# A change to a kernel

A Trainium2 kernel in Tile for eight cores. Each change is traced through the code before it is run; then its result is given, and at the end why.

## The inputs

From the reference program:

~~~python
kernel_name = 'mk_prb_d1_jaxref_r8_ab6775'
_drawn_inputs = setup_float32
def setup_float32(seed: int=0):
    np.random.seed(seed)
    _w = jnp.asarray
    def _L0_attn_setup():
        import jax, jax.numpy as jnp
        import numpy as np
        NUM_HEADS = 16
        PAD_ID = 0.0
        key = jax.random.key(0)
        ks = jax.random.split(key, 9)
        B, T, C = (2, 256, 128)
        x = jax.random.normal(ks[0], (B, T, C), dtype=jnp.float32)
        lim = (6.0 / (C + C)) ** 0.5
        def w(k):
            return jax.random.uniform(k, (C, C), dtype=jnp.float32, minval=-lim, maxval=lim)
        def b(k):
            return jax.random.uniform(k, (C,), dtype=jnp.float32)
        return {'x': x, 'wq_w': w(ks[1]), 'wq_b': b(ks[2]), 'wk_w': w(ks[3]), 'wk_b': b(ks[4]), 'wv_w': w(ks[5]), 'wv_b': b(ks[6]), 'wo_w': w(ks[7]), 'wo_b': b(ks[8])}
    _L0_attn_in = _L0_attn_setup()
    def _L0_ffn_setup():
        import jax, jax.numpy as jnp
        import numpy as np
        N_EXP = 8
        TOP_K = 2
        CAPACITY_FACTOR = 1.25
        key = jax.random.key(0)
        ks = jax.random.split(key, 5)
        B, T, D = (4, 128, 128)
        H = 4 * D
        E = N_EXP
        x = jax.random.normal(ks[0], (B, T, D), jnp.float32)
        gate_w = jax.random.normal(ks[1], (D, E), jnp.float32) * 0.02
        c_fc = jax.random.normal(ks[2], (E, D, H), jnp.float32) * 0.02
        fc_bias = jnp.zeros((E, 1, H), jnp.float32)
        c_proj = jax.random.normal(ks[3], (E, H, D), jnp.float32) * 0.02
        proj_bias = jnp.zeros((E, 1, D), jnp.float32)
        return dict(x=x, gate_w=gate_w, c_fc=c_fc, fc_bias=fc_bias, c_proj=c_proj, proj_bias=proj_bias)
    _L0_ffn_in = _L0_ffn_setup()
    _d = {'L0_attn_x': _L0_attn_in['x'], 'L0_attn_wq_w': _L0_attn_in['wq_w'], 'L0_attn_wq_b': _L0_attn_in['wq_b'], 'L0_attn_wk_w': _L0_attn_in['wk_w'], 'L0_attn_wk_b': _L0_attn_in['wk_b'], 'L0_attn_wv_w': _L0_attn_in['wv_w'], 'L0_attn_wv_b': _L0_attn_in['wv_b'], 'L0_attn_wo_w': _L0_attn_in['wo_w'], 'L0_attn_wo_b': _L0_attn_in['wo_b'], 'L0_ffn_gate_w': _L0_ffn_in['gate_w'], 'L0_ffn_c_fc': _L0_ffn_in['c_fc'], 'L0_ffn_fc_bias': _L0_ffn_in['fc_bias'], 'L0_ffn_c_proj': _L0_ffn_in['c_proj'], 'L0_ffn_proj_bias': _L0_ffn_in['proj_bias']}
    _x0 = _d['L0_attn_x']
    _d['L0_attn_x'] = jax.random.normal(jax.random.fold_in(jax.random.key(0), 1), (8, 512, 128), dtype=_x0.dtype)
    del _x0
    return _d
def setup_float32(seed=0):
    import zlib
    import numpy as np
    out = dict(_drawn_inputs(seed))
    spreads = {'L0_ffn_fc_bias': (0.0, 0.625), 'L0_ffn_proj_bias': (0.0, 0.1)}
    factors = {'L0_attn_wk_b': 8.0}
    for name, (base, spread) in spreads.items():
        noise = np.random.default_rng([zlib.crc32(name.encode()), seed]).standard_normal(out[name].shape)
        drawn = base * np.exp(spread * noise) if base else spread * noise
        out[name] = jnp.asarray(drawn.astype(out[name].dtype))
    for name, factor in factors.items():
        out[name] = (out[name] * factor).astype(out[name].dtype)
    return out
def setup_inputs():
    return {k: jnp.asarray(v).astype(jnp.bfloat16) for k, v in setup_float32(0).items()}
~~~

## The kernel

This version passes the check below.

~~~python
from contextlib import ExitStack
import numpy as np
import concourse.bass as bass
import concourse.tile as tile
from concourse import mybir
from concourse.libnrt import (
    PhysicalAddress,
    get_dma_mask_from_physical,
    logical_to_physical_core_id,
)
F32 = mybir.dt.float32
BF = mybir.dt.bfloat16
U32 = mybir.dt.uint32
ALU = mybir.AluOpType
ACTF = mybir.ActivationFunctionType
AX = mybir.AxisListType
ET = mybir.EngineType
GROUPS = [list(range(8))]
ALL = ("core_a", "core_b", "hbm")
C0 = 192
HC = C0 // 2
NS = 8 * C0
def input_shard_spec():
    return {"L0_attn_x": (ALL, None, None)}
def b3(ap, shape, pat, **kw):
    return ap.rearrange(pat, **kw).to_broadcast(shape)
def kernel(tc, ins, outs):
    nc = tc.nc
    x = ins["L0_attn_x"]
    out = outs[0]
    CAP = 1280.0
    SCALE = 8 ** -0.5
    V_ = nc.vector
    G_ = nc.gpsimd
    A_ = nc.scalar
    T_ = nc.tensor
    lt = np.zeros((8, 8), np.float32)
    for p in range(8):
        lt[p, :p] = 1.0
    lt_dram = nc.inline_tensor(lt, name="lt_tab")
    xgd = nc.dram_tensor("xgd", [NS + 1024, 128], BF)
    yd = nc.dram_tensor("yd", [NS, 128], BF)
    with (
        tc.sbuf_pool(name="const", bufs=1) as cp,
        tc.sbuf_pool(name="work", bufs=1) as wp,
        tc.sbuf_pool(name="pp", bufs=4) as pp,
        tc.psum_pool(name="psS", bufs=2) as psS,
        tc.psum_pool(name="psV", bufs=2) as psV,
        tc.psum_pool(name="psM", bufs=2) as psM,
        tc.manual_schedule(),
        ExitStack() as stack,
    ):
        Y = wp.tile([HC, 16, 128], BF, name="Y")
        Yg = wp.tile([128, 2, 4, 128], BF, name="Yg")
        xgT = wp.tile([128, 16, HC], BF, name="xgT")
        fin = [wp.tile([128, 256], BF, name=f"fin{h}") for h in range(2)]
        acc = wp.tile([128, 4, 128], F32, name="acc")
        NG = 18
        units = [("x", n) for n in range(NG)] + [("g", e) for e in range(8)] + [("x", n) for n in range(NG, 32)]
        live = {}
        pvs = {}
        def pre_unit(u):
            if u >= len(units):
                return
            kind, n = units[u]
            S = psS.tile([128, 4, 256], F32, name="S", tag="S")
            live[u] = [S, None]
            if kind == "x":
                j, g, kt = n // 8, n % 8 // 4, n % 4
                for i in range(2):
                    q = QH[j][g][:, 4 * i:4 * i + 4, :]
                    T_.matmul(S[:, 2 * i:2 * i + 2, :].rearrange("p a b -> p (a b)"),
                              lhsT=kT[g][:, 128 * kt:128 * (kt + 1)], rhs=q, start=True, stop=True)
            else:
                for t in range(4):
                    T_.matmul(S[:, t, 0:C0], lhsT=W1[:, n, t:512:4], rhs=xgT[:, 2 * n:2 * n + 2, :],
                              start=True, stop=True)
        def act_unit(u):
            kind, n = units[u]
            S = live[u][0]
            if kind == "x":
                P = pp.tile([128, 8, 128], BF, name="P", tag="P")
                A_.activation(P[:].rearrange("p h q -> p (h q)"), S[:].rearrange("p a b -> p (a b)"), ACTF.Exp, scale=SCALE)
            else:
                P = pp.tile([128, 4, C0], BF, name="H", tag="H")
                A_.activation(P[:], S[:, :, 0:C0], ACTF.Gelu)
            live[u][1] = P
        def post_unit(u):
            kind, n = units[u]
            P = live.pop(u)[1]
            if kind == "x":
                j, g, kt = n // 8, n % 8 // 4, n % 4
                if n % 8 == 0:
                    pvs[j] = psV.tile([128, 16, 9], F32, name="pv", tag="pv")
                for i in range(8):
                    h = 8 * g + i
                    T_.matmul(pvs[j][:, h, :], lhsT=P[:, i, :], rhs=V[:, kt, h, :],
                              start=(n % 8 == 0 and i == 0), stop=(kt == 3), skip_group_check=True)
            else:
                if n % 2 == 0:
                    pvs["y"] = psM.tile([HC, 4, 128], F32, name="y", tag="m")
                y = pvs["y"]
                for hf in range(2):
                    for t in range(4):
                        T_.matmul(y[:, 2 * (n % 2) + hf, :], lhsT=P[:, t, HC * hf:HC * (hf + 1)], rhs=W2[:, n, t, :],
                                  start=(t == 0), stop=(t == 3))
                if n % 2 == 1:
                    e2 = n // 2
                    V_.tensor_tensor(Y[:, 4 * e2:4 * e2 + 4, :].rearrange("p (e f) d -> p e f d", f=2),
                                     y[:].rearrange("p (e f) d -> p e f d", f=2),
                                     b3(pb[:, 2 * e2:2 * e2 + 2, :], [HC, 2, 2, 128], "p e (o d) -> p e o d", o=1), op=ALU.add)
                    nc.sync.dma_start(out=yd[4 * HC * e2:4 * HC * (e2 + 1), :].rearrange("(c p) d -> p c d", p=HC),
                                      in_=Y[:, 4 * e2:4 * e2 + 4, :])
        ot = {}
        def fin1(j):
            pv = pvs[j]
            rec = wp.tile([128, 16], F32, name=f"rec{j}")
            V_.reciprocal(rec[:], pv[:, :, 8])
            o = wp.tile([128, 16, 8], BF, name=f"o{j}")
            V_.tensor_tensor(o[:], pv[:, :, 0:8], b3(rec[:], [128, 16, 8], "p (h o) -> p h o", o=1), op=ALU.mult)
            ot[j] = o
        def fin2(j):
            pso = psM.tile([128, 128], BF, name="pso", tag="m")
            T_.transpose(pso[:], ot[j][:].rearrange("p h d -> p (h d)"), ident[:])
            oT = wp.tile([128, 128], BF, name=f"oT{j}")
            V_.tensor_scalar(oT[:], pso[:], colsT[:, 1:2], None, op0=ALU.add)
            ot[j] = oT
        def fin3(j, last):
            psa = psM.tile([128, 128], F32, name="psa", tag="m")
            T_.matmul(psa[:], lhsT=ot[j][:], rhs=WT[:, 3, :], start=True, stop=True)
            o_ = fin[j // 2][:, 128 * (j % 2):128 * (j % 2 + 1)] if last else acc[:, j, :]
            V_.tensor_tensor(o_, acc[:, j, :], psa[:], op=ALU.add)
        eps = cp.tile([128, 1], F32, name="eps")
        V_.memset(eps[:], 1e-5)
        ones = cp.tile([128, 128], BF, name="ones")
        V_.memset(ones[:], 1.0)
        scr = cp.tile([128, 1], F32, name="scr")
        A_.activation(scr[:], eps[:], ACTF.Exp)
        kT = [wp.tile([128, 512], BF, name=f"kT{s}") for s in range(2)]
        V_.memset(kT[0][64:128, :], 1.0)
        V_.memset(kT[1][0:64, :], 1.0)
        ones1 = cp.tile([1, 128], F32, name="ones1")
        V_.memset(ones1[:], 1.0)
        ident = cp.tile([128, 128], BF, name="ident")
        G_.memset(ident[:], 0.0)
        G_.affine_select(out=ident[:], in_=ident[:], compare_op=ALU.not_equal, fill=1.0, base=0,
                         pattern=[[-1, 128]], channel_multiplier=1)
        hm = cp.tile([128, 16], F32, name="hm")
        G_.memset(hm[:], 1.0)
        G_.affine_select(out=hm[:], in_=hm[:], compare_op=ALU.is_ge, fill=0.0, base=0,
                         pattern=[[-8, 16]], channel_multiplier=1)
        G_.affine_select(out=hm[:], in_=hm[:], compare_op=ALU.is_ge, fill=0.0, base=7,
                         pattern=[[8, 16]], channel_multiplier=-1)
        hx = [cp.tile([128, 8, 128], BF, name=f"hx{g}") for g in range(2)]
        for g in range(2):
            G_.tensor_copy(hx[g][:], b3(hm[:, 8 * g:8 * g + 8], [128, 8, 128], "p (h o) -> p h o", o=1))
        X = cp.tile([128, 4, 128], BF, name="X")
        nc.sync.dma_start(out=X[:], in_=x[:, :, :].rearrange("a (p j) c -> p (a j) c", j=4))
        W4 = [cp.tile([128, 128], BF, name=f"W4{i}") for i in range(4)]
        colb = cp.tile([128, 2], BF, name="colb")
        gw = cp.tile([128, 8], BF, name="gw")
        nc.sync.dma_start(out=W4[0][:], in_=ins["L0_attn_wq_w"][:, :])
        nc.sync.dma_start(out=W4[1][:], in_=ins["L0_attn_wk_w"][:, :])
        nc.sync.dma_start(out=colb[:, 0:1], in_=ins["L0_attn_wq_b"][:].rearrange("(c o) -> c o", o=1))
        nc.sync.dma_start(out=W4[2][:], in_=ins["L0_attn_wv_w"][:, :])
        nc.sync.dma_start(out=gw[:], in_=ins["L0_ffn_gate_w"][:, :])
        nc.sync.dma_start(out=W4[3][:], in_=ins["L0_attn_wo_w"][:, :])
        nc.sync.dma_start(out=colb[:, 1:2], in_=ins["L0_attn_wv_b"][:].rearrange("(c o) -> c o", o=1))
        W1 = cp.tile([128, 8, 512], BF, name="W1")
        nc.sync.dma_start(out=W1[:], in_=ins["L0_ffn_c_fc"][:, :, :].rearrange("e d h -> d e h"))
        pst = psV.tile([128, 2, 4, 128], BF, name="pst", tag="pv")
        pK = psV.tile([128, 384], F32, name="pK", tag="pv")
        psw = psM.tile([128, 4, 128], BF, name="psw", tag="m")
        pA = psM.tile([128, 296], F32, name="pA", tag="m")
        st = wp.tile([128, 4, 6], F32, name="st")
        mv = wp.tile([128, 4, 2], F32, name="mv")
        rstd = wp.tile([128, 4], F32, name="rstd")
        ve = wp.tile([128, 4], F32, name="ve")
        nhalf = cp.tile([128, 4], F32, name="nhalf")
        V_.memset(nhalf[:], -0.5)
        xn = wp.tile([128, 4, 128], BF, name="xn")
        xT = wp.tile([128, 512], BF, name="xT")
        xnT = wp.tile([128, 512], BF, name="xnT")
        qT = wp.tile([128, 512], BF, name="qT")
        colsT = cp.tile([128, 2], F32, name="colsT")
        WT = cp.tile([128, 4, 128], BF, name="WT")
        QH = [[wp.tile([128, 8, 128], BF, name=f"QH{a}{g}") for g in range(2)] for a in range(4)]
        S48 = [128, 4, 8]
        S248 = [128, 2, 4, 8]
        pre = wp.tile(S248, F32, name="pre")
        w = psS.tile([128, 512], F32, name="w", tag="S")
        def warmup(n):
            for _ in range(n):
                T_.matmul(w[:, 0:128], lhsT=ones[:], rhs=ones[:], start=True, stop=True)
        def norm(j):
            V_.tensor_scalar(xn[:, j, :], X[:, j, :], mv[:, j, 0:1], rstd[:, j:j + 1],
                             op0=ALU.subtract, op1=ALU.mult)
            T_.transpose(pst[:, 1, j, :], xn[:, j, :], ident[:])
        def qmask(j, g, lo=0, hi=8):
            V_.tensor_tensor(QH[j][g][:, lo:hi, :], b3(qT[:, 128 * j:128 * (j + 1)], [128, hi - lo, 128], "p (o q) -> p o q", o=1),
                             hx[g][:, lo:hi, :], op=ALU.mult)
        def rs(lo, hi):
            G_.tensor_scalar(ve[:, lo:hi], mv[:, lo:hi, 1], 1e-5, None, op0=ALU.add)
            G_.tensor_tensor(rstd[:, lo:hi], ve[:, lo:hi], nhalf[:, lo:hi], op=ALU.pow)
        warmup(17)
        for j in range(4):
            T_.transpose(pst[:, 0, j, :], X[:, j, :], ident[:])
        for i in range(2):
            T_.transpose(psw[:, i, :], W4[i][:], ident[:])
        warmup(4)
        V_.bn_stats(st[:, 0, :], X[:, 0, :])
        V_.bn_aggr(mv[:, 0, :], st[:, 0, :])
        rs(0, 1)
        A_.copy(WT[:, 0:2, :], psw[:, 0:2, :])
        V_.bn_stats(st[:, 1, :], X[:, 1, :])
        V_.bn_stats(st[:, 2, :], X[:, 2, :])
        norm(0)
        V_.bn_stats(st[:, 3, :], X[:, 3, :])
        for j in range(1, 4):
            V_.bn_aggr(mv[:, j, :], st[:, j, :])
        rs(1, 4)
        T_.transpose(psw[:, 2, :], W4[2][:], ident[:])
        warmup(2)
        V_.tensor_copy(colsT[:, 0:1], colb[:, 0:1])
        V_.tensor_copy(xnT[:, 0:128], pst[:, 1, 0, :])
        for i in range(2):
            T_.matmul(pA[:, 128 * i:128 * (i + 1)], lhsT=WT[:, i, :], rhs=xnT[:, 0:128], start=True, stop=True)
        warmup(3)
        A_.activation(qT[:, 0:128], pA[:, 0:128], ACTF.Identity, bias=colsT[:, 0:1], scale=1.0)
        A_.copy(kT[0][0:64, 0:128], pA[0:64, 128:256])
        A_.copy(kT[1][64:128, 0:128], pA[64:128, 128:256])
        V_.memset(pre[:, :, 0, :], 0.0)
        for j in range(1, 4):
            norm(j)
        warmup(4)
        qmask(0, 0, 0, 4)
        qmask(0, 0, 4, 8)
        A_.copy(xnT[:, 128:512], pst[:, 1, 1:4, :].rearrange("p a b -> p (a b)"))
        A_.copy(xT[:], pst[:, 0, :, :].rearrange("p a b -> p (a b)"))
        pre_unit(0)
        T_.matmul(pK[:], lhsT=WT[:, 1, :], rhs=xnT[:, 128:512], start=True, stop=True)
        V_.tensor_copy(kT[0][0:64, 128:512], pK[0:64, :])
        A_.copy(WT[:, 2, :], psw[:, 2, :])
        psg = pA[:, 256:296].rearrange("p (j e) -> p j e", e=8)
        for j in range(4):
            T_.matmul(psg[:, j, :], lhsT=xT[:, 128 * j:128 * (j + 1)], rhs=gw[:], start=True, stop=True)
        T_.matmul(psg[:, 4, :], lhsT=ones[:], rhs=gw[:], start=True, stop=True)
        T_.transpose(psw[:, 3, :], W4[3][:], ident[:])
        pre_unit(1)
        lg = wp.tile([128, 4, 8], F32, name="lg")
        km = wp.tile([128, 4], F32, name="km")
        V = wp.tile([128, 4, 16, 9], BF, name="V")
        V_.tensor_copy(lg[:], psg[:, 4:5, :].to_broadcast(S48))
        V_.tensor_tensor(km[:], X[:, :, 0], mv[:, :, 0], op=ALU.not_equal)
        V_.tensor_tensor(lg[:], lg[:], mv[:, :, 0:1].to_broadcast(S48), op=ALU.mult)
        V_.tensor_copy(V[:, :, :, 8], b3(km[:], [128, 4, 16], "p (j o) -> p j o", o=1))
        V_.tensor_tensor(lg[:], psg[:, 0:4, :], lg[:], op=ALU.subtract)
        V_.tensor_copy(WT[:, 3, :], psw[:, 3, :])
        psv = psM.tile([128, 4, 128], F32, name="psv", tag="m")
        for j in range(4):
            T_.matmul(psv[:, j, :], lhsT=xnT[:, 128 * j:128 * (j + 1)], rhs=WT[:, 2, :], start=True, stop=True)
        V_.tensor_copy(kT[1][64:128, 128:512], pK[64:128, :])
        def vcols(j):
            V_.tensor_scalar(V[:, j, :, 0:8], psv[:, j, :].rearrange("p (h d) -> p h d", d=8),
                             km[:, j:j + 1], None, op0=ALU.mult)
        psq = psM.tile([128, 384], F32, name="psq", tag="m")
        T_.matmul(psq[:], lhsT=WT[:, 0, :], rhs=xnT[:, 128:512], start=True, stop=True)
        upper = cp.tile([128, 128], BF, name="upper")
        G_.affine_select(out=upper[:], in_=ones[:], compare_op=ALU.is_gt, fill=0.0, base=0,
                         pattern=[[1, 128]], channel_multiplier=-1)
        iota8 = cp.tile([128, 8], F32, name="iota8")
        G_.iota(iota8[:], pattern=[[1, 8]], base=0, channel_multiplier=0, allow_small_or_imprecise_dtypes=True)
        eoff = cp.tile([128, 8], F32, name="eoff")
        G_.iota(eoff[:], pattern=[[C0, 8]], base=0, channel_multiplier=0, allow_small_or_imprecise_dtypes=True)
        trash = cp.tile([128, 2, 4], F32, name="trash")
        G_.iota(trash[:], pattern=[[512, 2], [128, 4]], base=NS, channel_multiplier=1, allow_small_or_imprecise_dtypes=True)
        Z = cp.tile([HC, 16, 128], BF, name="Z")
        G_.memset(Z[:], 0.0)
        nc.sync.dma_start(out=xgd[0:NS, :].rearrange("(c p) d -> p c d", p=HC), in_=Z[:])
        W1b = cp.tile([128, 8, 512], BF, name="W1b")
        nc.sync.dma_start(out=W1b[:], in_=ins["L0_ffn_c_fc"][:, 127:128, :].rearrange("e o h -> o e h").broadcast_to([128, 8, 512]))
        bo = cp.tile([128, 128], BF, name="bo")
        nc.sync.dma_start(out=bo[:], in_=ins["L0_attn_wo_b"][:].rearrange("(o c) -> o c", o=1).broadcast_to([128, 128]))
        W2 = cp.tile([128, 8, 4, 128], BF, name="W2")
        nc.sync.dma_start(out=W2[:], in_=ins["L0_ffn_c_proj"][:, :, :].rearrange("e (p t) d -> p e t d", t=4))
        pb = cp.tile([HC, 8, 128], BF, name="pb")
        nc.sync.dma_start(out=pb[:], in_=ins["L0_ffn_proj_bias"][:, :, :].rearrange("e o d -> o e d").broadcast_to([HC, 8, 128]))
        pid = nc.sync.partition_id()
        ltm = cp.tile([128, 8], F32, name="ltm")
        nc.sync.dma_start(out=ltm[:], in_=lt_dram[bass.ds(pid, 1), :].broadcast_to([128, 8]))
        m8 = wp.tile([128, 4, 8], F32, name="m8")
        i8 = wp.tile([128, 4, 8], U32, name="i8")
        i8f = wp.tile([128, 2, 4], F32, name="i8f")
        oh = wp.tile(S248, F32, name="oh")
        tot = wp.tile([128, 2, 8], BF, name="tot")
        lower = wp.tile([128, 2, 8], F32, name="lower")
        mine = wp.tile([1, 16], F32, name="mine")
        slot = wp.tile([128, 2, 4], F32, name="slot")
        vk = wp.tile([128, 2, 4], F32, name="vk")
        sidx = wp.tile([128, 2, 4], U32, name="sidx")
        gidx = wp.tile([128, 2, 4], U32, name="gidx")
        xs = wp.tile([128, 4, 128], BF, name="xs")
        XG = wp.tile([HC, 16, 128], BF, name="XG")
        every = wp.tile([1, 8, 16], F32, name="every")
        outbuf = [cp.tile([128, 8, 256], BF, name=f"outbuf{h}") for h in range(2)]
        dl = wp.tile([128, 4], F32, name="dl")
        ed = wp.tile([128, 4], F32, name="ed")
        wk = wp.tile([128, 2, 4], F32, name="wk")
        wf = wp.tile([128, 2, 4], F32, name="wf")
        G_.tensor_copy(xs[:], xn[:])
        G_.memset(xs[:, :, 127:128], 1.0)
        for h in range(2):
            G_.memset(outbuf[h][:], 0.0)
        def route_a():
            for j in range(4):
                V_.max(m8[:, j, :], lg[:, j, :])
            vcols(0)
            for j in range(4):
                V_.max_index(i8[:, j, :], m8[:, j, :], lg[:, j, :])
            vcols(1)
            V_.tensor_copy(i8f[:].rearrange("p k j -> p j k"), i8[:, :, 0:2])
            vcols(2)
            V_.tensor_tensor(oh[:], b3(iota8[:], S248, "p (a b e) -> p a b e", a=1, b=1),
                             b3(i8f[:], S248, "p k (j o) -> p k j o", o=1), op=ALU.is_equal)
            vcols(3)
            V_.tensor_copy(pre[:, :, 1, :], oh[:, :, 0, :])
            V_.tensor_tensor(pre[:, :, 2, :], oh[:, :, 0, :], oh[:, :, 1, :], op=ALU.add)
            qmask(0, 1, 0, 4)
            V_.tensor_tensor(pre[:, :, 3, :], pre[:, :, 2, :], oh[:, :, 2, :], op=ALU.add)
            qmask(0, 1, 4, 8)
            V_.tensor_tensor(tot[:], pre[:, :, 3, :], oh[:, :, 3, :], op=ALU.add)
            V_.tensor_scalar(qT[:, 128:512], psq[:], colsT[:, 0:1], None, op0=ALU.add)
        def route_b():
            psc = psM.tile([128, 2, 16], F32, name="psc", tag="m")
            T_.matmul(psc[:, 0, :], lhsT=upper[:], rhs=tot[:].rearrange("p k e -> p (k e)"), start=True, stop=True)
            T_.matmul(psc[:, 1, :], lhsT=ones[:], rhs=tot[:].rearrange("p k e -> p (k e)"), start=True, stop=True)
            V_.tensor_copy(lower[:], psc[:, 0, :].rearrange("p (k e) -> p k e", k=2))
            V_.tensor_copy(mine[:], psc[0:1, 1, :])
            V_.tensor_tensor(pre[:], pre[:], b3(lower[:], S248, "p k (o e) -> p k o e", o=1), op=ALU.add)
            qmask(1, 0, 0, 2)
            a48 = wp.tile(S48, F32, name="a48")
            V_.tensor_tensor(a48[:], pre[:, 0], pre[:, 1], op=ALU.add)
            qmask(1, 0, 2, 4)
            tmp2 = wp.tile(S248, F32, name="tmp2")
            V_.tensor_tensor(tmp2[:], oh[:], b3(a48[:], S248, "p (o j) e -> p o j e", o=1), op=ALU.mult)
            qmask(1, 0, 4, 6)
            V_.tensor_reduce(vk[:], tmp2[:], axis=AX.X, op=ALU.add)
            qmask(1, 0, 6, 8)
            V_.scalar_tensor_tensor(slot[:], i8f[:], float(C0), vk[:], op0=ALU.mult, op1=ALU.add)
            V_.tensor_scalar(vk[:], vk[:], float(C0), None, op0=ALU.is_lt)
            sd = wp.tile([128, 2, 4], F32, name="sd")
            V_.tensor_tensor(sd[:], slot[:], trash[:], op=ALU.subtract)
            V_.tensor_tensor(sd[:], sd[:], vk[:], op=ALU.mult)
            V_.tensor_tensor(sidx[:], sd[:], trash[:], op=ALU.add)
            V_.tensor_tensor(gidx[:], slot[:], vk[:], op=ALU.mult)
            sent = []
            for k in range(2):
                for j in range(4):
                    i_ = G_.indirect_dma_start(xgd[:, :], bass.IndirectOffsetOnAxis(sidx[:, k, j:j + 1], 0),
                                               xs[:, j, :], None)
                    for o_ in sent:
                        tc.declare_no_dep(i_.ins, o_.ins, reason="every pick has a row of its own")
                    sent.append(i_)
        def w1_bias():
            V_.tensor_tensor(W1[:], W1[:], W1b[:], op=ALU.subtract)
            nc.sync.dma_start(out=W1[127:128, :, :], in_=ins["L0_ffn_fc_bias"][:, :, :].rearrange("e o h -> o e h"))
            nc.sync.dma_start(out=XG[:], in_=xgd[0:NS, :].rearrange("(c p) d -> p c d", p=HC))
        def exchange(cc):
            inc = cc.remote_dma_broadcast_einops(every[:], mine[:], remote_sem=cc.sems[2], repeat="R p f -> S p R f")
            cc.wait_inc(cc.sems[2], inc, acquire=[every[:]])
            G_.tensor_tensor(acc[:], X[:], b3(bo[:], [128, 4, 128], "p (o c) -> p o c", o=1), op=ALU.add)
        def weights_a():
            V_.tensor_tensor(dl[:], m8[:, :, 1], m8[:, :, 0], op=ALU.subtract)
            V_.tensor_tensor(dl[:], dl[:], rstd[:], op=ALU.mult)
            A_.activation(ed[:], dl[:], ACTF.Exp)
        def weights_b():
            V_.tensor_scalar(wk[:, 1, :], ed[:], 1.0, None, op0=ALU.add)
            V_.reciprocal(wk[:, 0, :], wk[:, 1, :])
            V_.tensor_tensor(wk[:, 1, :], wk[:, 0, :], ed[:], op=ALU.mult)
            pse = psM.tile([128, 8, 16], F32, name="pse", tag="m")
            T_.matmul(pse[:].rearrange("p r e -> p (r e)"), lhsT=ones1[:], rhs=every[:].rearrange("p r e -> p (r e)"),
                      start=True, stop=True)
            cnt = wp.tile([128, 8, 16], F32, name="cnt")
            V_.tensor_tensor(cnt[:], pse[:], b3(ltm[:], [128, 8, 16], "p (r o) -> p r o", o=1), op=ALU.mult)
            base = wp.tile([128, 2, 8], F32, name="base")
            V_.tensor_reduce(base[:].rearrange("p k e -> p (k e)"), cnt[:].rearrange("p r e -> p e r"), axis=AX.X, op=ALU.add)
            tot1 = wp.tile([128, 8], F32, name="tot1")
            V_.tensor_reduce(tot1[:], pse[:, :, 0:8].rearrange("p r e -> p e r"), axis=AX.X, op=ALU.add)
            V_.tensor_tensor(base[:, 1, :], base[:, 1, :], tot1[:], op=ALU.add)
            V_.tensor_tensor(pre[:], pre[:], b3(base[:], S248, "p k (o e) -> p k o e", o=1), op=ALU.add)
            keep = wp.tile(S248, F32, name="keep")
            V_.tensor_scalar(keep[:], pre[:], CAP, None, op0=ALU.is_lt)
            V_.tensor_tensor(keep[:], keep[:], oh[:], op=ALU.mult)
            V_.tensor_reduce(wf[:], keep[:], axis=AX.X, op=ALU.add)
            V_.tensor_tensor(wf[:], wf[:], wk[:], op=ALU.mult)
            V_.tensor_tensor(wf[:], wf[:], vk[:], op=ALU.mult)
        def moe_in(hh):
            ps = psM.tile([128, 8, HC], BF, name=f"psxg{hh}", tag="m")
            for c in range(8):
                T_.transpose(ps[:, c, :], XG[:, 8 * hh + c, :], ident[0:HC, 0:HC])
            V_.tensor_copy(xgT[:, 8 * hh:8 * hh + 8, :], ps[:])
        def gather():
            for j in range(4):
                for k in range(2):
                    G_.indirect_dma_start(Yg[:, k, j, :], None, yd[:, :],
                                          bass.IndirectOffsetOnAxis(gidx[:, k, j:j + 1], 0))
        def combine(j, last):
            V_.scalar_tensor_tensor(acc[:, j, :], Yg[:, 0, j, :], wf[:, 0, j:j + 1], acc[:, j, :], op0=ALU.mult, op1=ALU.add)
            o_ = fin[j // 2][:, 128 * (j % 2):128 * (j % 2 + 1)] if last else acc[:, j, :]
            V_.scalar_tensor_tensor(o_, Yg[:, 1, j, :], wf[:, 1, j:j + 1], acc[:, j, :], op0=ALU.mult, op1=ALU.add)
        def ship(h):
            for arm in tc.SwitchCoreId([ET.Pool], n=256):
                r = arm.logical % 8
                src = logical_to_physical_core_id(arm.logical, arm.node_id_4, trn_type="TRN2")
                dst = logical_to_physical_core_id(arm.logical - r, arm.node_id_4, trn_type="TRN2")
                pa = PhysicalAddress.from_phys(dst)
                cc.remote_dma(outbuf[h][:, r, :], fin[h][:], remote_sem=cc.sems[h], pid=pa.pnc,
                              routing_id=arm.pa.rid, dma_engine_mask=get_dma_mask_from_physical(src, dst))
                if r == 0:
                    n = 0
                    for rr in range(8):
                        s2 = logical_to_physical_core_id(arm.logical + rr, arm.node_id_4, trn_type="TRN2")
                        n += bin(get_dma_mask_from_physical(s2, dst)).count("1")
                    cc.wait_inc(cc.sems[h], n, acquire=[outbuf[h][:]])
            ov = out[:, :, :].rearrange("r (p q) c -> p r (q c)", p=128)
            nc.sync.dma_start(out=ov[:, :, 256 * h:256 * (h + 1)], in_=outbuf[h][:])
        route_a()
        cc = stack.enter_context(tc.collective(replica_groups=GROUPS, sems=3,
                                               shared_outs=[every[:], outbuf[0][:], outbuf[1][:]]))
        xu = {n: u for u, (k, n) in enumerate(units) if k == "x"}
        gu = {n: u for u, (k, n) in enumerate(units) if k == "g"}
        hooks = {}
        def at(u, f, *a):
            hooks.setdefault(u, []).append((f, a))
        at(2, route_b)
        at(2, lambda: V_.tensor_copy(colsT[:, 1:2], colb[:, 1:2]))
        at(5, lambda: w1_bias())
        at(7, qmask, 1, 1)
        at(8, weights_a)
        at(9, exchange, cc)
        at(11, qmask, 2, 0)
        at(14, qmask, 2, 1)
        at(17, qmask, 3, 0)
        at(17, qmask, 3, 1)
        for j in range(4):
            at(xu[8 * j + 7], fin1, j)
            if j < 3:
                at(xu[8 * j + 7] + 1, fin2, j)
                at(xu[8 * j + 7] + 2, fin3, j, False)
        at(gu[0] - 4, moe_in, 0)
        at(gu[0] - 3, moe_in, 1)
        at(gu[0] - 3, weights_b)
        at(gu[7], gather)
        for u in range(len(units)):
            act_unit(u)
            pre_unit(u + 2)
            post_unit(u)
            for f, a_ in hooks.get(u, []):
                f(*a_)
        for j in range(2):
            combine(j, True)
        ship(0)
        combine(2, True)
        combine(3, False)
        fin2(3)
        fin3(3, True)
        ship(1)
~~~

## The check

Each version is built for the chip and then run in the instruction-level simulator with its race detector on. The run must end, and the outputs must be finite and agree with the reference within bounds. A version can fail by a data race, a semaphore race, a deadlock, NaN or inf, wrong values, a read of memory that it has not written, or a refusal by the build. The simulator fills memory that was never written with NaN and refuses most reads of bytes that still belong to an earlier tile. Tile gives a tile its slot at its first write; tiles of one tag take their slots in the order in which the code first writes them, while other ready work may be reordered; a deadlock over slots is found when the kernel is built. The race detector takes semaphore waits and drains, with what follows from them, as order. Queue order serves between TensorE's matmuls and transposes, except in the row-tile case below; on another engine it does not order a compute instruction's write after an earlier compute instruction's read, whatever the distance. It also counts as data races, when nothing orders them, two engines on one PSUM bank and 32-partition quadrant, reads included; two matmuls from different row tiles of one tiling mode into one bank and quadrant; and two Pool instructions in which different Q7 cores both read or both write the same 16 partitions, the cores being counted from each operand's start partition. A wait on an engine's compute instruction covers its earlier compute instructions. Most reads of SBUF or PSUM bytes last written under another tensor's name are refused, padding included.

## Change 1, to the kernel above

~~~diff
--- before.py
+++ after.py
@@ -11,6 +11,7 @@
 F32 = mybir.dt.float32
 BF = mybir.dt.bfloat16
 U32 = mybir.dt.uint32
+F16 = mybir.dt.float16
 ALU = mybir.AluOpType
 ACTF = mybir.ActivationFunctionType
 AX = mybir.AxisListType
@@ -38,7 +39,6 @@
     for p in range(8):
         lt[p, :p] = 1.0
     lt_dram = nc.inline_tensor(lt, name="lt_tab")
-    xgd = nc.dram_tensor("xgd", [NS + 1024, 128], BF)
     yd = nc.dram_tensor("yd", [NS, 128], BF)
     with (
         tc.sbuf_pool(name="const", bufs=1) as cp,
@@ -52,10 +52,10 @@
     ):
         Y = wp.tile([HC, 16, 128], BF, name="Y")
         Yg = wp.tile([128, 2, 4, 128], BF, name="Yg")
-        xgT = wp.tile([128, 16, HC], BF, name="xgT")
+        xgT = wp.tile([128, NS], BF, name="xgT")
         fin = [wp.tile([128, 256], BF, name=f"fin{h}") for h in range(2)]
         acc = wp.tile([128, 4, 128], F32, name="acc")
-        NG = 18
+        NG = 12
         units = [("x", n) for n in range(NG)] + [("g", e) for e in range(8)] + [("x", n) for n in range(NG, 32)]
         live = {}
         pvs = {}
@@ -73,7 +73,7 @@
                               lhsT=kT[g][:, 128 * kt:128 * (kt + 1)], rhs=q, start=True, stop=True)
             else:
                 for t in range(4):
-                    T_.matmul(S[:, t, 0:C0], lhsT=W1[:, n, t:512:4], rhs=xgT[:, 2 * n:2 * n + 2, :],
+                    T_.matmul(S[:, t, 0:C0], lhsT=W1[:, n, t:512:4], rhs=xgT[:, C0 * n:C0 * (n + 1)],
                               start=True, stop=True)
         def act_unit(u):
             kind, n = units[u]
@@ -135,7 +135,7 @@
         ones = cp.tile([128, 128], BF, name="ones")
         V_.memset(ones[:], 1.0)
         scr = cp.tile([128, 1], F32, name="scr")
-        A_.activation(scr[:], eps[:], ACTF.Exp)
+        A_.activation(scr[:], eps[:], ACTF.Sqrt)
         kT = [wp.tile([128, 512], BF, name=f"kT{s}") for s in range(2)]
         V_.memset(kT[0][64:128, :], 1.0)
         V_.memset(kT[1][0:64, :], 1.0)
@@ -152,8 +152,9 @@
         G_.affine_select(out=hm[:], in_=hm[:], compare_op=ALU.is_ge, fill=0.0, base=7,
                          pattern=[[8, 16]], channel_multiplier=-1)
         hx = [cp.tile([128, 8, 128], BF, name=f"hx{g}") for g in range(2)]
-        for g in range(2):
+        def hxfill(g):
             G_.tensor_copy(hx[g][:], b3(hm[:, 8 * g:8 * g + 8], [128, 8, 128], "p (h o) -> p h o", o=1))
+        hxfill(0)
         X = cp.tile([128, 4, 128], BF, name="X")
         nc.sync.dma_start(out=X[:], in_=x[:, :, :].rearrange("a (p j) c -> p (a j) c", j=4))
         W4 = [cp.tile([128, 128], BF, name=f"W4{i}") for i in range(4)]
@@ -167,7 +168,13 @@
         nc.sync.dma_start(out=W4[3][:], in_=ins["L0_attn_wo_w"][:, :])
         nc.sync.dma_start(out=colb[:, 1:2], in_=ins["L0_attn_wv_b"][:].rearrange("(c o) -> c o", o=1))
         W1 = cp.tile([128, 8, 512], BF, name="W1")
-        nc.sync.dma_start(out=W1[:], in_=ins["L0_ffn_c_fc"][:, :, :].rearrange("e d h -> d e h"))
+        W1b = cp.tile([128, 8, 512], BF, name="W1b")
+        nc.sync.dma_start(out=W1[127:128, :, :], in_=ins["L0_ffn_fc_bias"][:, :, :].rearrange("e o h -> o e h"))
+        for h in range(2):
+            sl = slice(4 * h, 4 * h + 4)
+            nc.sync.dma_start(out=W1[0:127, sl, :], in_=ins["L0_ffn_c_fc"][sl, 0:127, :].rearrange("e d h -> d e h"))
+            nc.sync.dma_start(out=W1b[0:127, sl, :],
+                              in_=ins["L0_ffn_c_fc"][sl, 127:128, :].rearrange("e o h -> o e h").broadcast_to([127, 4, 512]))
         pst = psV.tile([128, 2, 4, 128], BF, name="pst", tag="pv")
         pK = psV.tile([128, 384], F32, name="pK", tag="pv")
         psw = psM.tile([128, 4, 128], BF, name="psw", tag="m")
@@ -210,15 +217,18 @@
         warmup(4)
         V_.bn_stats(st[:, 0, :], X[:, 0, :])
         V_.bn_aggr(mv[:, 0, :], st[:, 0, :])
-        rs(0, 1)
-        A_.copy(WT[:, 0:2, :], psw[:, 0:2, :])
+        A_.activation(ve[:, 0:1], mv[:, 0, 1:2], ACTF.Sqrt, bias=eps[:], scale=1.0)
+        A_.activation(scr[:], ve[:, 0:1], ACTF.Exp, scale=0.0)
         V_.bn_stats(st[:, 1, :], X[:, 1, :])
         V_.bn_stats(st[:, 2, :], X[:, 2, :])
+        V_.reciprocal(rstd[:, 0:1], ve[:, 0:1])
         norm(0)
+        V_.tensor_copy(WT[:, 0:2, :], psw[:, 0:2, :])
         V_.bn_stats(st[:, 3, :], X[:, 3, :])
         for j in range(1, 4):
             V_.bn_aggr(mv[:, j, :], st[:, j, :])
         rs(1, 4)
+        hxfill(1)
         T_.transpose(psw[:, 2, :], W4[2][:], ident[:])
         warmup(2)
         V_.tensor_copy(colsT[:, 0:1], colb[:, 0:1])
@@ -270,15 +280,8 @@
                          pattern=[[1, 128]], channel_multiplier=-1)
         iota8 = cp.tile([128, 8], F32, name="iota8")
         G_.iota(iota8[:], pattern=[[1, 8]], base=0, channel_multiplier=0, allow_small_or_imprecise_dtypes=True)
-        eoff = cp.tile([128, 8], F32, name="eoff")
-        G_.iota(eoff[:], pattern=[[C0, 8]], base=0, channel_multiplier=0, allow_small_or_imprecise_dtypes=True)
-        trash = cp.tile([128, 2, 4], F32, name="trash")
-        G_.iota(trash[:], pattern=[[512, 2], [128, 4]], base=NS, channel_multiplier=1, allow_small_or_imprecise_dtypes=True)
-        Z = cp.tile([HC, 16, 128], BF, name="Z")
-        G_.memset(Z[:], 0.0)
-        nc.sync.dma_start(out=xgd[0:NS, :].rearrange("(c p) d -> p c d", p=HC), in_=Z[:])
-        W1b = cp.tile([128, 8, 512], BF, name="W1b")
-        nc.sync.dma_start(out=W1b[:], in_=ins["L0_ffn_c_fc"][:, 127:128, :].rearrange("e o h -> o e h").broadcast_to([128, 8, 512]))
+        rowno = cp.tile([128, C0], F16, name="rowno")
+        G_.iota(rowno[:], pattern=[[1, C0]], base=1, channel_multiplier=0, allow_small_or_imprecise_dtypes=True)
         bo = cp.tile([128, 128], BF, name="bo")
         nc.sync.dma_start(out=bo[:], in_=ins["L0_attn_wo_b"][:].rearrange("(o c) -> o c", o=1).broadcast_to([128, 128]))
         W2 = cp.tile([128, 8, 4, 128], BF, name="W2")
@@ -297,10 +300,11 @@
         mine = wp.tile([1, 16], F32, name="mine")
         slot = wp.tile([128, 2, 4], F32, name="slot")
         vk = wp.tile([128, 2, 4], F32, name="vk")
-        sidx = wp.tile([128, 2, 4], U32, name="sidx")
         gidx = wp.tile([128, 2, 4], U32, name="gidx")
         xs = wp.tile([128, 4, 128], BF, name="xs")
-        XG = wp.tile([HC, 16, 128], BF, name="XG")
+        G = wp.tile([128, 4, NS], BF, name="G")
+        ohs = wp.tile(S48, F32, name="ohs")
+        rsel = wp.tile(S48, F32, name="rsel")
         every = wp.tile([1, 8, 16], F32, name="every")
         outbuf = [cp.tile([128, 8, 256], BF, name=f"outbuf{h}") for h in range(2)]
         dl = wp.tile([128, 4], F32, name="dl")
@@ -340,38 +344,36 @@
             qmask(1, 0, 0, 2)
             a48 = wp.tile(S48, F32, name="a48")
             V_.tensor_tensor(a48[:], pre[:, 0], pre[:, 1], op=ALU.add)
+            V_.tensor_tensor(ohs[:], oh[:, 0], oh[:, 1], op=ALU.add)
             qmask(1, 0, 2, 4)
+            V_.scalar_tensor_tensor(rsel[:], a48[:], 1.0, ohs[:], op0=ALU.add, op1=ALU.mult)
+            qmask(1, 0, 4, 8)
+        def route_c():
             tmp2 = wp.tile(S248, F32, name="tmp2")
-            V_.tensor_tensor(tmp2[:], oh[:], b3(a48[:], S248, "p (o j) e -> p o j e", o=1), op=ALU.mult)
-            qmask(1, 0, 4, 6)
+            V_.tensor_tensor(tmp2[:], oh[:], b3(rsel[:], S248, "p (o j) e -> p o j e", o=1), op=ALU.mult)
             V_.tensor_reduce(vk[:], tmp2[:], axis=AX.X, op=ALU.add)
-            qmask(1, 0, 6, 8)
             V_.scalar_tensor_tensor(slot[:], i8f[:], float(C0), vk[:], op0=ALU.mult, op1=ALU.add)
-            V_.tensor_scalar(vk[:], vk[:], float(C0), None, op0=ALU.is_lt)
-            sd = wp.tile([128, 2, 4], F32, name="sd")
-            V_.tensor_tensor(sd[:], slot[:], trash[:], op=ALU.subtract)
-            V_.tensor_tensor(sd[:], sd[:], vk[:], op=ALU.mult)
-            V_.tensor_tensor(sidx[:], sd[:], trash[:], op=ALU.add)
-            V_.tensor_tensor(gidx[:], slot[:], vk[:], op=ALU.mult)
-            sent = []
-            for k in range(2):
-                for j in range(4):
-                    i_ = G_.indirect_dma_start(xgd[:, :], bass.IndirectOffsetOnAxis(sidx[:, k, j:j + 1], 0),
-                                               xs[:, j, :], None)
-                    for o_ in sent:
-                        tc.declare_no_dep(i_.ins, o_.ins, reason="every pick has a row of its own")
-                    sent.append(i_)
-        def w1_bias():
-            V_.tensor_tensor(W1[:], W1[:], W1b[:], op=ALU.subtract)
-            nc.sync.dma_start(out=W1[127:128, :, :], in_=ins["L0_ffn_fc_bias"][:, :, :].rearrange("e o h -> o e h"))
-            nc.sync.dma_start(out=XG[:], in_=xgd[0:NS, :].rearrange("(c p) d -> p c d", p=HC))
+            V_.tensor_scalar(vk[:], vk[:], float(C0), None, op0=ALU.is_le)
+            V_.scalar_tensor_tensor(gidx[:], slot[:], 1.0, vk[:], op0=ALU.subtract, op1=ALU.mult)
+            V_.tensor_tensor(dl[:], m8[:, :, 1], m8[:, :, 0], op=ALU.subtract)
+            V_.tensor_tensor(dl[:], dl[:], rstd[:], op=ALU.mult)
+        def hot(e):
+            for j in range(4):
+                V_.tensor_scalar(G[:, j, C0 * e:C0 * (e + 1)], rowno[:], rsel[:, j, e:e + 1], None, op0=ALU.is_equal)
+        def moe_in(t):
+            n = 2 * C0
+            ps = psM.tile([128, n], F32, name=f"psxg{t}", tag="m")
+            for j in range(4):
+                T_.matmul(ps[:], lhsT=xs[:, j, :], rhs=G[:, j, n * t:n * (t + 1)], start=(j == 0), stop=(j == 3))
+            V_.tensor_copy(xgT[:, n * t:n * (t + 1)], ps[:])
+        def w1_bias(t):
+            sl = slice(2 * t, 2 * t + 2)
+            G_.tensor_tensor(W1[0:127, sl, :], W1[0:127, sl, :], W1b[0:127, sl, :], op=ALU.subtract)
         def exchange(cc):
             inc = cc.remote_dma_broadcast_einops(every[:], mine[:], remote_sem=cc.sems[2], repeat="R p f -> S p R f")
             cc.wait_inc(cc.sems[2], inc, acquire=[every[:]])
             G_.tensor_tensor(acc[:], X[:], b3(bo[:], [128, 4, 128], "p (o c) -> p o c", o=1), op=ALU.add)
         def weights_a():
-            V_.tensor_tensor(dl[:], m8[:, :, 1], m8[:, :, 0], op=ALU.subtract)
-            V_.tensor_tensor(dl[:], dl[:], rstd[:], op=ALU.mult)
             A_.activation(ed[:], dl[:], ACTF.Exp)
         def weights_b():
             V_.tensor_scalar(wk[:, 1, :], ed[:], 1.0, None, op0=ALU.add)
@@ -394,11 +396,6 @@
             V_.tensor_reduce(wf[:], keep[:], axis=AX.X, op=ALU.add)
             V_.tensor_tensor(wf[:], wf[:], wk[:], op=ALU.mult)
             V_.tensor_tensor(wf[:], wf[:], vk[:], op=ALU.mult)
-        def moe_in(hh):
-            ps = psM.tile([128, 8, HC], BF, name=f"psxg{hh}", tag="m")
-            for c in range(8):
-                T_.transpose(ps[:, c, :], XG[:, 8 * hh + c, :], ident[0:HC, 0:HC])
-            V_.tensor_copy(xgT[:, 8 * hh:8 * hh + 8, :], ps[:])
         def gather():
             for j in range(4):
                 for k in range(2):
@@ -432,24 +429,30 @@
         hooks = {}
         def at(u, f, *a):
             hooks.setdefault(u, []).append((f, a))
-        at(2, route_b)
-        at(2, lambda: V_.tensor_copy(colsT[:, 1:2], colb[:, 1:2]))
-        at(5, lambda: w1_bias())
-        at(7, qmask, 1, 1)
-        at(8, weights_a)
-        at(9, exchange, cc)
+        at(3, route_b)
+        at(3, hot, 0)
+        at(3, hot, 1)
+        at(3, qmask, 1, 1)
+        at(4, lambda: [w1_bias(t) for t in range(4)])
+        at(4, exchange, cc)
+        for t in range(1, 4):
+            at(4, hot, 2 * t)
+            at(4, hot, 2 * t + 1)
+            at(5 + t, moe_in, t - 1)
+        at(8, route_c)
+        at(9, moe_in, 3)
+        at(6, lambda: V_.tensor_copy(colsT[:, 1:2], colb[:, 1:2]))
+        at(10, weights_a)
         at(11, qmask, 2, 0)
-        at(14, qmask, 2, 1)
-        at(17, qmask, 3, 0)
+        at(11, qmask, 2, 1)
+        at(14, qmask, 3, 0)
         at(17, qmask, 3, 1)
         for j in range(4):
             at(xu[8 * j + 7], fin1, j)
             if j < 3:
                 at(xu[8 * j + 7] + 1, fin2, j)
                 at(xu[8 * j + 7] + 2, fin3, j, False)
-        at(gu[0] - 4, moe_in, 0)
-        at(gu[0] - 3, moe_in, 1)
-        at(gu[0] - 3, weights_b)
+        at(gu[0] + 2, weights_b)
         at(gu[7], gather)
         for u in range(len(units)):
             act_unit(u)
~~~

### Trace

1. Hunks in order.
- F16 alias.
- `xgd` dropped.
- `xgT` becomes [128, 1536]; NG 18→12; the g rhs slice becomes `C0*n:C0*(n+1)`.
- `scr` warms Sqrt.
- `hx` fill is split into `hxfill(0)` early and `hxfill(1)` after `rs(1, 4)`.
- W1 loads rows 0..126 in halves, with row 127 straight from the bias; W1b has 127 rows.
- Token tile 0's rstd comes from ScalarE Sqrt plus a VectorE reciprocal; the WT[0:2] copy moves to VectorE.
- `eoff`, `trash`, `Z`, `XG`, `sidx` go; `rowno`, `G`, `ohs`, `rsel` come.
- `route_b` is shortened; `route_c`, `hot`, a new `moe_in` and a Pool `w1_bias` are added.
- Hooks are rescheduled.

2. rstd for j=0. `A_.activation(ve[:, 0:1], mv[:, 0, 1:2], ACTF.Sqrt, bias=eps[:])` gives sqrt(var+1e-5) and reciprocal gives rstd; `rs(1, 4)` fills columns 1..3 of both tiles. The column ranges are disjoint, and every column is written before `norm` or `dl` reads it. Is Sqrt accurate enough? The Trainium skill, on ScalarE activation LUTs, warns of a budget of 65536 ULP for sqrt but measures at most 58 ULP over [1,2). Variances here are near 1, and the result is rounded to bf16. The same page says the back end places table loads before functions outside the active set, so Sqrt then Exp is served. `scr` with scale 0.0 is exp(0)=1, finite and never read.

3. WT[0:2] copy. It reads `psw[:, 0:2, :]` after both transposes; the next write is `T_.transpose(psw[:, 2, :]...)`, in the same bank on TensorE. Tile tracks that pair by bank and inserts the wait. The matmuls into pA read WT afterwards.

4. hx. `qmask(0, 0, ...)` needs hx[0], filled by `hxfill(0)`. The first hx[1] read is `qmask(0, 1, 0, 4)` in `route_a`, after `hxfill(1)` in code.

5. W1. Row 127 comes from fc_bias; rows 0:127 from c_fc with e slices 0:4 and 4:8; W1b rows 0:127 hold row 127 of c_fc broadcast. `w1_bias(t)`, t=0..3, covers experts {0,1}, {2,3}, {4,5}, {6,7}, rows 0..126 only. Is W1b row 127 read, unwritten? No: both operands slice `0:127`. Algebra: the normalised row sums to about 0, so xn·W equals the sum over d<127 of xn_d(W_d−W_127), and xs column 127 is 1.0, which adds the bias. Pool operands are all in SBUF and start at partition 0, so each core keeps its own 16 partitions. The last subtract is issued at u=4; the first W1 read is `pre_unit(12)`, issued at u=10, and reads all 128 rows, all written.

6. One-hot ranks. `a48 = pre[:,0] + pre[:,1]` is the 0-based rank of a token at each expert, counting both pick columns; a token's two picks name different experts, so ranks are unique. `ohs` is 1 on picked experts. `rsel = (a48+1)*ohs`: 1-based rank or 0. `rowno` runs 1..192, exact in fp16. `hot(e)` sets G[:, j, 192e + r] = 1 where rowno=r+1 equals rsel. First case: rank 0 gives rsel 1, column 192e. Middle: rank 95 gives column 192e+95. Last: rank 191 gives 192e+191. Rank 192 gives 193, which matches nothing, and 0 matches nothing. The scalar is a [128,1] fp32 AP, and the stream is fp16 converted to fp32. Is a 16-bit iota output legal? The call passes `allow_small_or_imprecise_dtypes=True`, and GpSimd writes SBUF here; the Trainium skill does not say more on that dtype.

7. route_c. `vk` sums oh*rsel = rank+1; `slot = 192e + rank + 1`; `vk` becomes rank+1 ≤ 192; `gidx = (slot−1)*vk` = 192e+rank, or 0 if dropped. Minimum is 0, maximum 7·192+191 = 1535, inside yd's 1536 rows. Could moving this to u=8 read a changed `pre`? It reads rsel, fixed at u=3; after u=3 `pre` is altered only in `weights_b` at u=14. gather is at u=19 and weights_b's vk read at 14, both later than 8. dl is written at 8 and read by `weights_a` at 10; ed is used at 14.

8. moe_in. n=384, ps is [128,384] F32 = 1536 B, one bank. Trips j=0..3: start at j=0, stop at j=3, one group alone in its bank. lhsT xs[:, j, :] is tokens by d, rhs G is tokens by slots, output d by slot. t=0 covers columns 0:384, t=3 covers 1152:1536. hot(0), hot(1) are at 3, hot(2..7) at 4; moe_in 0..3 at 6,7,8,9. Products are one bf16 value times 1.0, so xgT is exact; an empty slot is zero in every row. xs is fully written before the unit loop. `pre_unit(12)` at u=10 reads `xgT[:, 0:192]`, written at u=6.

9. Slots of tag "m" (2): psw, pA, psv, psq, psc (u=3), psxg0 (6), psxg1 (7), psxg2 (8), pso0 (8), psxg3 (9), psa0 (9), y01 (12), y23 (14), pse (14), y45 (16), y67 (18), and later pso and psa for j=1..3. psc needs psv released: `vcols(3)` is in route_a. psxg0 needs psq: the qT copy is in route_a. pse opens while y23 is open: y01 was read at u=13, so one slot is free. y45 opens after both pse, last read in `weights_b` at 14, and y23, read out at 15. psv and psq follow the last reads of pA (psg into lg) and psw. No wait points forward in code.

10. Tag "pv": pv0 replaces pst at u=0, its last read being the ScalarE xT copy. pv1 opens at u=8 on pK, read before; pv1 now stays open across the g units, n=8..11 then 12..15 at u=20..23. Does a g matmul clear its bits? y and S lie in other pools' banks, and two live tiles never share a bank, so its partial sums survive. pv2 at u=24 takes pv0's slot after fin1(0) at u=7.

11. Query masks: QH[1][0] complete in route_b at u=3 (0:2, 2:4, 4:8); pre of n=8 is issued at u=6. QH[1][1] at 3, its pre at 18. QH[2] at 11, first pre at 22. QH[3][0] at 14, [3][1] at 17, pre at 30 and 34. qT[128:512] is written at the end of route_a.

12. colsT[:,1:2] is written at 6, read by fin2(0) at 8. acc is written by exchange at 4, read by fin3(0) at 9. `mine` is written at 3, before exchange at 4; the Pool work ahead of its wait (the W1 subtracts) depends only on local DMAs, so no core's wait depends on a later instruction. `every` is read at 14 under the acquire.

13. Removed waits: the xgd scatter, reload and Z fill all go together with their only readers. No remaining line names `trash`, `sidx`, `XG` or `xgd`. SBUF: G adds 12288 B, Z and XG return 8192 B; the total is near 110 KiB against about 208, far from the limit.

14. Race view of new pairs: the in-place W1 subtract precedes TensorE reads; DMA rows 127 and 0..126 are disjoint; G and rsel are written once each. Tile supplies these semaphores from the access history.

15. Weighing: no fault is found. The riskiest new access is the G/xgT path, closed by `hot` at 3 and 4 before `moe_in` at 6 to 9, before `pre_unit(12)` at 10. Residual doubt lies in the fp16 iota and the builder's acceptance of mixed dtypes. The forecast is a pass.

Verdict before the run: it passes the check (chance of passing: 88 in 100).

### Result

The version passed the check.

## Why change 1 passed

A near version read memory that it had not written, or went out of bounds:

~~~text
concourse.bass_interp.WorkerFailure: Worker process crashed during simulation: 1 (exit code 1), 2 (exit code 1), 3 (exit code 1), 4 (exit code 1), 5 (exit code 1), 6 (exit code 1), 7 (exit code 1), 8 (exit code 1)
Worker 1 raised RuntimeError: Attempt to read data for sbuf tensor colsT_180 (id: 40) accessed memory that's uninitialized
(The other workers' errors are in this exception's `raised`, and on stderr.)
~~~

From that version to this one:

~~~diff
--- before.py
+++ after.py
@@ -442,5 +442,5 @@
         at(8, route_c)
         at(9, moe_in, 3)
-        at(9, lambda: V_.tensor_copy(colsT[:, 1:2], colb[:, 1:2]))
+        at(6, lambda: V_.tensor_copy(colsT[:, 1:2], colb[:, 1:2]))
         at(10, weights_a)
         at(11, qmask, 2, 0)
~~~

The easiest break was the second column of `colsT`, whose write the change moves from `at(2, ...)` to `at(6, lambda: V_.tensor_copy(colsT[:, 1:2], colb[:, 1:2]))`. Its first reader is `fin2(0)`, in `V_.tensor_scalar(oT[:], pso[:], colsT[:, 1:2], None, op0=ALU.add)`. With NG = 12, `xu[7]` is 7, so `fin1(0)` runs at u=7, `fin2(0)` at u=8 and `fin3(0)` at u=9. Column 0 is written in the prologue, and nothing else writes column 1. A write at u=6 is two units ahead of the read.

The near version put the copy at u=9, one unit after the u=8 read. Its message, "Attempt to read data for sbuf tensor colsT_180 (id: 40) accessed memory that's uninitialized", names the tensor but not the instruction; the code gives the reader: column 1 alone was still unwritten, only `fin2` reads it, and `fin2(0)` is the only such call before u=9. The rule comes from the code and the message: a dependency is traced from an earlier write to a later read in code order, so a copy written after its reader cannot be waited for.

The new dispatch path holds too. `hot` runs at 3 and 4, `moe_in` at 6 to 9, and the first expert matmul is issued by `pre_unit(12)` at u=10. W1's row 127 comes straight from the bias, and the subtract stays in rows 0 to 126.

The trace in hindsight. The forecast was right. Step 12 decided it: "`colsT[:,1:2]` is written at 6, read by fin2(0) at 8" is exactly the margin that the near version lost, although step 15 ranked the G/xgT path as riskier. Recounted: `pre_unit(12)` at u=10, expert units 12 to 19, gather at 19, slot indices 0 to 1535, and 1536 B for each `psxg` tile. No conclusion is false here, but step 12's "its wait" is loose: `cc.wait_inc` only declares the count and holds no engine, so the wait falls on the first later access to `every`, the `pse` matmul at u=14. No step rested on left-out lines. The open doubts, the fp16 `iota` output and the fp16 stream compared with an fp32 scalar, are settled for the build and simulator; no chip run is shown.

To carry over. When work is moved between hooks of an unrolled schedule, recompute the unit of each first reader, such as `xu[7] + 1`, and check that every column written only by the moved hook is written earlier in code order.
